# A change to a kernel

A Trainium2 kernel in raw Bass for eight cores. Each change is traced through the code before it is run; then its result is given, and at the end why.

## The inputs

From the reference program:

~~~python
kernel_name = 'mk_seq_preln_d1_jaxref_r4_77cb8c'
_drawn_inputs = setup_inputs
def setup_inputs(seed: int=0):
    np.random.seed(seed)
    _w = jnp.asarray
    def _L0_attn_setup():
        import jax, jax.numpy as jnp
        import numpy as np
        BLOCK = 64
        EPS = 1e-06
        def _silu(x):
            return x * jax.nn.sigmoid(x)
        key = jax.random.key(seed)
        k1, k2, k3, k4 = jax.random.split(key, 4)
        embed_dim, hidden_dim = (512, 512)
        b, n, h = (2, 1024, 16)
        x = jax.random.normal(k1, (b, n, embed_dim), dtype=jnp.float32)
        slope_rate = jax.random.uniform(k2, (h, 1, 1), dtype=jnp.float32, minval=0.01, maxval=1.0)
        W_qkvu = jax.random.normal(k3, (4 * hidden_dim, embed_dim), dtype=jnp.float32) / np.sqrt(embed_dim)
        W_out = jax.random.normal(k4, (embed_dim, hidden_dim), dtype=jnp.float32) / np.sqrt(hidden_dim)
        return {'x': x, 'slope_rate': slope_rate, 'W_qkvu': W_qkvu, 'W_out': W_out}
    _L0_attn_in = _L0_attn_setup()
    def _L0_ffn_setup():
        import jax, jax.numpy as jnp
        import numpy as np
        HIDDEN = 512
        INTER = 1408
        B, S = (2, 512)
        def _ternary(key, shape):
            return jax.random.randint(key, shape, -1, 2).astype(jnp.float32)
        key = jax.random.key(seed)
        ks = jax.random.split(key, 7)
        x = jax.random.normal(ks[0], (B, S, HIDDEN), dtype=jnp.float32)
        gate_w = _ternary(ks[1], (INTER, HIDDEN))
        up_w = _ternary(ks[2], (INTER, HIDDEN))
        down_w = _ternary(ks[3], (HIDDEN, INTER))
        gate_s = jax.random.uniform(ks[4], (INTER,), minval=0.01, maxval=0.1, dtype=jnp.float32)
        up_s = jax.random.uniform(ks[5], (INTER,), minval=0.01, maxval=0.1, dtype=jnp.float32)
        down_s = jax.random.uniform(ks[6], (HIDDEN,), minval=0.01, maxval=0.1, dtype=jnp.float32)
        return {'x': x, 'gate_w': gate_w, 'up_w': up_w, 'down_w': down_w, 'gate_s': gate_s, 'up_s': up_s, 'down_s': down_s}
    _L0_ffn_in = _L0_ffn_setup()
    _d = {'L0_attn_x': _L0_attn_in['x'], 'L0_attn_slope_rate': _L0_attn_in['slope_rate'], 'L0_attn_W_qkvu': _L0_attn_in['W_qkvu'], 'L0_attn_W_out': _L0_attn_in['W_out'], 'L0_ffn_gate_w': _L0_ffn_in['gate_w'], 'L0_ffn_up_w': _L0_ffn_in['up_w'], 'L0_ffn_down_w': _L0_ffn_in['down_w'], 'L0_ffn_gate_s': _L0_ffn_in['gate_s'], 'L0_ffn_up_s': _L0_ffn_in['up_s'], 'L0_ffn_down_s': _L0_ffn_in['down_s']}
    _x0 = _d['L0_attn_x']
    _d['L0_attn_x'] = jax.random.normal(jax.random.fold_in(jax.random.key(seed), 1), (4, 1024, 512), dtype=_x0.dtype)
    del _x0
    return _d
def setup_inputs(seed=0):
    import zlib
    import numpy as np
    out = dict(_drawn_inputs(seed))
    spreads = {}
    factors = {}
    for name, (base, spread) in spreads.items():
        noise = np.random.default_rng([zlib.crc32(name.encode()), seed]).standard_normal(out[name].shape)
        drawn = base * np.exp(spread * noise) if base else spread * noise
        out[name] = jnp.asarray(drawn.astype(out[name].dtype))
    for name, factor in factors.items():
        out[name] = (out[name] * factor).astype(out[name].dtype)
    return out
~~~

## The kernel

This version passes the check below. Parts that the changes do not touch are left out, as marked.

~~~python
from contextlib import ExitStack
import concourse.bass as bass
from concourse import mybir
F32 = mybir.dt.float32
F16 = mybir.dt.float16
BF16 = mybir.dt.bfloat16
I32 = mybir.dt.int32
ALU = mybir.AluOpType
ACT = mybir.ActivationFunctionType
AX_X = mybir.AxisListType.X
P = 128
NCORES = 8
B, T, D = 4, 1024, 512
HALVES = NCORES // B
TOK = T // HALVES
H, DH = 16, 32
HPG = P // DH
HG = H // HPG
DC = D // P
FF = 1408
FC = FF // P
C = 128
NT = TOK // C
HALF = TOK // 2
LN_EPS, RMS_EPS = 1e-5, 1e-6
W_UP = 2.0 ** 15
X_UP = 2.0 ** 10
XW_DOWN = 1.0 / (X_UP * W_UP)
QKV_UP = 2.0 ** 10
PROB_DOWN = 2.0 ** -14
# ... lines 31 to 38 left out
RSQRT_SEED = float(0x5F3759DF)
C_IDENT, C_BLOCK, N_CONST = 0, P, 2 * P
C_NEGREL, C_MASK, C_NEGPOS, C_AHEAD, C_BAND, C_INSIDE, C_NEGDIST = (i * P for i in range(7))
N_SETUP = C_NEGDIST + NT
S_TOK, S_FEAT = 0, H
S_GATE, S_UP = S_FEAT + HG, S_FEAT + HG + FC
N_SMALL = S_UP + FC
BLOCKS = {"k": DC, "v": DC, "q": DC, "u": DC, "o": DC, "gate": FC, "up": FC, "down": FC}
PIECES = ([("k0", "k", 0, 2), ("k1", "k", 2, 1), ("k2", "k", 3, 1), ("v0", "v", 0, 2), ("v1", "v", 2, 2)]
# ... lines 48 to 51 left out
PIECE_NO = {p[0]: n for n, p in enumerate(PIECES)}
GROUPS = [("k", ("k0", "k1", "k2")), ("v", ("v0", "v1")), ("q", ("q",)), ("u", ("u",)), ("o", ("o",))]
# ... lines 54 to 57 left out
MATS = tuple(BLOCKS)
# ... lines 59 to 64 left out
    return sum(PIECES[PIECE_NO[p]][3] if per_block(name) else 1 for p in pieces)
RAW_RING = 3
OWN_RAW = ("up2", "down0", "down1")
IN_RING = [("k0", "k1", "k2"), ("v0", "v1")] + [(p[0],) for p in PIECES if p[1] not in "kv" and p[0] not in OWN_RAW]
RING_NO = {p: n for n, ps in enumerate(IN_RING) for p in ps}
# ... lines 70 to 74 left out
GT_AT, WO_AT, RES_AT, X2_AT = 2, 3, 3, 6
# ... lines 76 to 85 left out
def build_program(nc, x_own, x_pre, w_in, w_down_s, small_in, out):
    OUT_TILES = [(t, 0, D) for t in range(NT - 1)] + [(NT - 1, i * D // 2, (i + 1) * D // 2) for i in range(2)]
    with ExitStack() as ctx:
        def sb(name, shape, dt=F32):
            return ctx.enter_context(nc.sbuf_tensor(name, [P] + shape, dt))
        def sem(name):
            return ctx.enter_context(nc.semaphore(name))
# ... lines 93 to 108 left out
        raw = sb("raw", [RAW_RING, PIECE])
        xa = sb("xa", [NT, D])
# ... lines 111 to 116 left out
        att_h = sb("att_h", [FC * TOK])
# ... lines 118 to 122 left out
        flat = {p: parts(*place[p], [n * D]) for p, _, _, n in PIECES}
        def weight(m, s, i):
            p, _, b0, _ = next(x for x in PIECES if x[1] == m and x[2] <= i < x[2] + x[3])
            return flat[p][s][:, (i - b0) * D:(i - b0 + 1) * D]
        xtp, xto = parts(pre_v, 0, [DC, TOK]), parts(xto_region, 0, [DC, TOK])
# ... lines 128 to 133 left out
        x2, xn2 = xa, xb
        p32 = [att_h[:, 0:1024], gate_region[:, 2 * PIECE:2 * PIECE + 1024]]
        probs = parts(att_h, 1024, [HPG, HG, C])
        decay = att_h[:, 3072:5120]
        q_decay = att_h[:, 5120:5632].rearrange("p (g m) -> p g m", g=HG)
        k32 = att_h[:, 0:2048].rearrange("p (n f) -> p n f", n=NT)
        h_t = parts(att_h, 0, [FC, TOK])
        kd_region = sb("kd_region", [2, D])
        kd32 = [kd_region[:, i, :] for i in range(2)]
        state0 = sb("state0", [HG, P])
        state = [state0] + [xa[:, i, :].rearrange("p (g e) -> p g e", g=HG) for i in range(1, NT)]
        o_sb, u_sb = sb("o_sb", [2, D]), sb("u_sb", [NT, D])
# ... lines 146 to 155 stand in the diff
        w_scale = sb("w_scale", [len(GROUPS), 2])
        inv = sb("inv", [FC + 1])
        sc_out = sb("sc_out", [8])
        unit, sc_gate, sc_up, sc_dn = (sb(n, [FC]) for n in ("unit", "sc_gate", "sc_up", "sc_dn"))
        s_pow = sb("s_pow", [2, FC])
        ss_o, rms = sb("ss_o", [NT]), sb("rms", [5, NT])
# ... lines 162 to 167 left out
        bank_of = {}
        ident = cst[:, C_IDENT:C_IDENT + P]
        block_mask = cst[:, C_BLOCK:C_BLOCK + P]
        KINDS = ("xp", "kp", "vp", "xo", "stp", "ko", "qo", "vo", "kt", "sc", "o", "st", "u", "gt", "wo",
                 "x2", "gu", "dn", "fl", "nm")
        pe = {k: sem(f"pe_{k}") for k in KINDS}
        freed = {k: sem(f"{k}_read") for k in KINDS[:-1]}
        freed["nm"] = pw_ready = sem("pw_ready")
        raw_loaded = [sem(f"raw_loaded{i}") for i in range(RAW_RING)]
# ... lines 177 to 196 stand in the diff
        o_copied, r_ready, g_done = sem("o_copied"), sem("r_ready"), sem("g_done")
        silu_done, h_hi, h_lo, final = sem("silu_done"), sem("h_hi"), sem("h_lo"), sem("final")
        STACK_DMAS = 3 * HPG * 16
        def tile(t):
            return slice(t * C, (t + 1) * C)
        def raw_of(n):
            name, _, _, blocks = PIECES[n]
            if name in OWN_RAW:
                return own_raw[name][:, 0:blocks * D]
            at = PIECES[n][2] * D if PIECES[n][1] in "kv" else 0
            return raw[:, RING_NO[name] % RAW_RING, at:at + blocks * D]
        def raw_sem(n):
            name = PIECES[n][0]
            if name in OWN_RAW:
                return own_loaded[OWN_RAW.index(name)], 16
            r = RING_NO[name]
            if r < 2:
                return first_loaded[name], 16
            return raw_loaded[r % RAW_RING], 16 * (r // RAW_RING + (r % RAW_RING == 2))
        def wait_raw(eng, n):
            eng.wait_ge(*raw_sem(n))
# ... lines 218 to 224 stand in the diff
            def load(piece):
                n = PIECE_NO[piece]
# ... lines 227 to 233 stand in the diff
                sp.wait_ge(low, HG)
                for r, s in enumerate(order):
                    for j in range(HPG):
                        sp.dma_start(dst.rearrange("p (g j) t -> p g j t", j=HPG)[r * DH:(r + 1) * DH, :, j, :],
                                     src[s][j * DH:(j + 1) * DH, :, :]).then_inc(done, 16)
# ... lines 239 to 244 stand in the diff
            sp.dma_start(xb[:], rows(x_own, 0, NT)).then_inc(xo_loaded, 16)
            for piece in ("q", "u", "o", "gate0", "up0"):
                load(piece)
            sp.wait_ge(pe["stp"], 1)
# ... lines 249 to 252 left out
            sp.wait_ge(pe["kt"], NT - 1)
            sp.dma_start(xa[:, 0, :], x_own[0:C, :]).then_inc(res_loaded[0], 16)
            load("gate2")
            sp.wait_ge(inter_done, 1)
            sp.wait_ge(state_decayed, 1)
            sp.dma_start(d_row, w_down_s).then_inc(drow_loaded, 16)
            for t in range(1, NT):
                sp.wait_ge(inter_done, t + 1)
                if t + 1 < NT:
                    sp.wait_ge(state_decayed, t + 1)
                sp.dma_start(xa[:, t, :], x_own[tile(t), :]).then_inc(res_loaded[t], 16)
            sp.wait_ge(pe["vo"], NT)
            sp.wait_ge(pe["u"], NT)
# ... lines 266 to 268 left out
            sp.wait_ge(pe["wo"], NT)
            load("down1")
            for n, (t, a, b) in enumerate(OUT_TILES):
                sp.wait_ge(final, n + 1)
                sp.dma_start(out[t * C:(t + 1) * C, a:b], x2[:, t, a:b]).then_inc(stored, 16)
            sp.wait_ge(stored, 16 * len(OUT_TILES))
        @block.tensor
        def _(te):
# ... lines 277 to 290 left out
            def norms(name):
# ... lines 292 to 295 left out
                nc.tensor.matmul(ps[:, 0:n], ones[:], ss[:, g, 0:n], start=True, stop=True).then_inc(pe["nm"], 1)
# ... lines 297 to 320 left out
            def two_tiles(kind, m):
                banks = claim(kind), claim(kind)
                def run(t, term):
                    s, w = term
                    for c in range(DC):
                        piece = next(p[0] for p in PIECES if p[1] == m and p[2] <= c < p[2] + p[3])
                        if w == 0:
                            te.wait_ge(w_hi, PIECE_NO[piece] + 1)
# ... lines 329 to 334 left out
                te.wait_ge(x_hi, 1)
                run(0, TERMS[0])
                te.wait_ge(freed["xp"], 1)
                run(0, TERMS[2])
                te.wait_ge(x_hi, 2)
                run(1, TERMS[0])
                te.wait_ge(freed["xp"], 2)
# ... lines 342 to 382 left out
            def from_state(c):
                ps = claim("o")
                te.wait_ge(q_dec_done, HG)
# ... lines 386 to 410 left out
            def k_transposes(c):
                te.wait_ge(freed["ko"], HG)
# ... lines 413 to 430 left out
            def look(i):
                pieces = LOOKS[i][0]
                te.wait_ge(looked, sum(len(ps) for ps, _ in LOOKS[:i + 1]))
# ... lines 434 to 451 left out
            te.wait_ge(ones_ready, 1)
            keep_warm(WARM_FIRST)
            te.wait_ge(cst_ready, 1)
# ... lines 455 to 551 left out
            def down(i, terms):
                weights_ready(te, f"down{i}")
                _, _, b0, blocks = PIECES[PIECE_NO[f"down{i}"]]
# ... lines 555 to 561 left out
                            last = nc.tensor.matmul(ps[:, a:b], h_t[s][:, c, tile(t)], weight("down", w, c)[:, a:b],
                                                    start=(c == 0 and n == 0), stop=(c == FC - 1 and n == len(terms) - 1),
                                                    skip_group_check=True)
# ... lines 565 to 574 left out
        def _(act):
            copy = lambda dst, src, **k: nc.scalar.activation(dst, src, ACT.Copy, **k)
            def square(name, pieces=None):
                g = GROUP_NO[name]
                for p in pieces or GROUPS[g][1]:
                    n = PIECE_NO[p]
                    _, m, b0, blocks = PIECES[n]
                    wait_raw(act, n)
                    if m == "down":
                        act.wait_ge(pw_ready, GROUP_NO[f"gu{p[-1]}"] + 1)
                    step = 1 if per_block(name) else blocks
                    for b in range(0, blocks, step):
                        cols = slice(b * D, (b + step) * D)
                        col = b0 + b if m == "down" else blocks * scale_no(p) + b if per_block(name) else GROUPS[g][1].index(p)
                        last = nc.scalar.activation(flat[p][1][:, cols].bitcast(BF16), raw_of(n)[:, cols],
                                                    ACT.Square, accum_out=ss[:, g, col:col + 1],
                                                    scale=unit[:, col:col + 1] if m == "down" else 1.0)
                if p == GROUPS[g][1][-1]:
                    last.then_inc(squares, 1)
            def high(p):
                n, g = PIECE_NO[p], GROUP_OF[p]
                _, m, b0, blocks = PIECES[n]
                act.wait_ge(pw_ready, g + 1)
                if m == "down":
                    for b in range(blocks):
                        last = copy(flat[p][0][:, b * D:(b + 1) * D], raw_of(n)[:, b * D:(b + 1) * D],
                                    scale=sc_dn[:, b0 + b:b0 + b + 1])
                else:
                    last = copy(flat[p][0], raw_of(n), scale=w_scale[:, g, scale_no(p):scale_no(p) + 1])
                last.then_inc(w_hi, 1)
            def x_high(kind, dst, t, done, scale, ps):
                act.wait_ge(pe[kind], t + 1)
                copy(dst[0][:, :, tile(t)], ps[:].rearrange("p (c t) -> p c t", c=DC), scale=scale).then_inc(done, 1)
# ... lines 608 to 613 left out
            def v_high(kind, dst, t, n):
                act.wait_ge(pe[kind], t + 1)
                copy(dst[0][:, t, :], bank_of[kind, t][:], scale=QKV_UP * XW_DOWN).then_inc(v_hi, 1)
            def silu_kp(t):
                act.wait_ge(pe["kp"], t + 1)
                nc.scalar.activation(k32[:, t, :], bank_of["kp", t][:], ACT.Silu, scale=SC_K).then_inc(freed["kp"], 1)
            def silu_own(kind, dst, dst_hi, g, scale, inv_, done):
                act.wait_ge(pe[kind], g + 1)
                nc.scalar.activation(dst[:, g, :], bank_of[kind, g][:], ACT.Silu, scale=scale).then_inc(freed[kind], 1)
                act.wait_ge(freed[kind], g + 1)
                copy(dst_hi[:, g, :], dst[:, g, :], scale=inv_).then_inc(done, 1)
            def p_high(c, half):
                act.wait_ge(freed["sc"], 2 * c + half + 1)
# ... lines 627 to 636 stand in the diff
            def o_out(c):
                act.wait_ge(pe["o"], c + 1)
                if c >= 2:
                    act.wait_ge(pe["gt"], c - 1)
                copy(o_sb[:, c % 2, :], bank_of["o", c][:]).then_inc(o_copied, 1)
# ... lines 642 to 679 stand in the diff
            square("q")
            silu_kp(3)
            square("u")
            v_high("vp", v_pre, 0, 0)
            v_high("vp", v_pre, 1, 1)
# ... lines 685 to 694 left out
            act.wait_ge(pe["xp"], NT)
            act.wait_ge(pe["stp"], 1)
            for g in range(HG):
# ... lines 698 to 700 left out
                if g == 2:
                    act.wait_ge(mask_done, 1)
                    square("gu0", ["gate0"])
            act.wait_ge(pe["xo"], NT)
            act.wait_ge(q_decay_ready, 1)
            for g in range(HG):
                silu_own("qo", q_t, q_parts[0], g, SC_Q, IQ, q_hi)
                if g == 1:
                    act.wait_ge(pe["ko"], HG)
# ... lines 710 to 726 left out
            act.wait_ge(pe["qo"], HG)
            square("gu1", ["gate1"])
            for c in range(NT):
# ... lines 730 to 748 left out
                    p_high(c + 1, 1)
                if c < 2:
                    o_out(c)
                if c == 0:
# ... lines 753 to 760 stand in the diff
            def hidden_high(k):
                half, c = STEPS[k]
                act.wait_ge(freed["gu"], k + 1)
                copy(h_t[0][:, c, half * HALF:(half + 1) * HALF], h32[:, k % 2, :]).then_inc(h_hi, 1)
            for k, (half, c) in enumerate(STEPS):
                act.wait_ge(pe["gu"], k + 1)
                if k >= 2:
                    act.wait_ge(freed["gu"], k - 1)
                nc.scalar.activation(silu_g[:, k % 2, :], bank_of["gu", k][:, 0:HALF], ACT.Silu,
                                     scale=sc_gate[:, c:c + 1]).then_inc(silu_done, 1)
                if k == GT_SPLIT_AT:
# ... lines 772 to 780 stand in the diff
                if k in FFN_SQUARES:
                    square(GROUPS[GROUP_OF[FFN_SQUARES[k][0]]][0], FFN_SQUARES[k])
                for piece in FFN_HIGHS.get(k, ()):
                    high(piece)
            hidden_high(2 * FC - 1)
        @block.vector
        def _(dve):
            ts, tt, stt = nc.vector.tensor_scalar, nc.vector.tensor_tensor, nc.vector.scalar_tensor_tensor
            count = [0]
            def link(ins):
                count[0] += 1
                ins.then_inc(chain, 1)
                dve.wait_ge(chain, count[0])
            def linked(ins):
                count[0] += 1
                ins.then_inc(chain, 1)
                n = count[0]
                yield
                dve.wait_ge(chain, n)
            def in_turn(*chains):
                chains = list(chains)
                while chains:
                    chains = [c for c in chains if next(c, "end") != "end"]
            def rsqrt(y, t, vv):
                yield from linked(ts(y.bitcast(I32), vv.bitcast(I32), -0.5, RSQRT_SEED, ALU.mult, ALU.add))
                for _ in range(3):
# ... lines 807 to 824 stand in the diff
                        last = nc.vector.bn_stats(stats[:, t, :], src[:, t, :])
                    yield from linked(last)
                for t in range(t0, t0 + n):
                    last = nc.vector.bn_aggr(mv[:, t, :], stats[:, t, :])
                yield from linked(last)
                vv, t_, y = (ln_y[:, r, t0:t0 + n] for r in range(3))
                yield from linked(ts(vv, mv[:, t0:t0 + n, 1], LN_EPS, None, ALU.add))
                yield from rsqrt(y, t_, vv)
                if between:
                    between()
                for t in range(t0, t0 + n):
                    ts(dst[:, t, :], src[:, t, :], mv[:, t, 0:1], ln_y[:, 2, t:t + 1], ALU.subtract, ALU.mult).then_inc(done, 1)
            def known(ins):
                ins.then_inc(pw_ready, 1)
            def powers(name):
                g = GROUP_NO[name]
                n = n_norms(g)
                m = 2 if name.startswith("gu") else 1
                wide = m + n if m == 2 else 1
                total, scales = norm[:, 0, 0:m], pw[:, g, 0:m]
                dve.wait_ge(pe["nm"], g + 1)
                norm_ps = bank_of["nm", g]
                if m == 2:
                    yield from linked(ts(norm[:, 0, m:wide], norm_ps[:, 0:n], TINY, None, ALU.max))
                    yield from linked(nc.vector.tensor_reduce(total, norm[:, 0, m:wide].rearrange("p (m b) -> p m b", m=m), axis=AX_X, op=ALU.add))
                elif n > 1:
                    yield from linked(nc.vector.tensor_reduce(total, norm_ps[:, 0:n], axis=AX_X, op=ALU.add))
                    yield from linked(ts(total, total, TINY, None, ALU.max))
                else:
                    yield from linked(ts(total, norm_ps[:, 0:1], TINY, None, ALU.max))
                a, b = norm[:, 0, 0:wide], norm[:, 1, 0:wide]
                yield from linked(ts(b.bitcast(I32), a.bitcast(I32), 0.5, HALF_EXPONENT, ALU.mult, ALU.add))
                yield from linked(ts(pw[:, g, 0:wide].bitcast(I32), b.bitcast(I32), EXPONENT, None, ALU.bitwise_and))
                yield from linked(nc.vector.reciprocal(inv[:, 0:m], scales))
                last = ts(w_scale[:, g, 0:m], inv[:, 0:m], W_UP, None, ALU.mult)
                if name in ("k", "v", "u"):
                    known(last)
                else:
                    yield from linked(last)
# ... lines 864 to 866 left out
            def low(p):
                n, g = PIECE_NO[p], GROUP_OF[p]
                _, m, b0, blocks = PIECES[n]
                dve.wait_ge(w_hi, n + 1)
                if m == "down":
                    for b in range(blocks):
                        cols = slice(b * D, (b + 1) * D)
                        last = stt(flat[p][1][:, cols], raw_of(n)[:, cols], sc_dn[:, b0 + b:b0 + b + 1], flat[p][0][:, cols],
                                   ALU.mult, ALU.subtract)
                else:
                    last = stt(flat[p][1], raw_of(n), w_scale[:, g, scale_no(p):scale_no(p) + 1], flat[p][0], ALU.mult, ALU.subtract)
                last.then_inc(w_lo, 1)
# ... lines 879 to 890 left out
            def look(p):
                i = next(i for i, (ps, _) in enumerate(LOOKS) if p in ps)
                n = LOOKS[i][0].index(p)
                dve.wait_ge(*low_done(p))
# ... lines 895 to 903 left out
            def kd_own_made(c):
# ... lines 905 to 907 left out
                tt(kd32[n % 2].rearrange("p (h d) -> p h d", h=H), bank_of["kt", c][:].rearrange("p (h d) -> p h d", h=H),
                   k_decay[:, NT - 1, :].unsqueeze(2).to_broadcast([P, H, DH]), ALU.mult).then_inc(freed["kt"], 1)
# ... lines 910 to 916 left out
            def weigh(c, half):
                if half == 0:
                    dve.wait_ge(pe["sc"], c + 1)
                    if c == 0:
                        dve.wait_ge(mask_done, 1)
# ... lines 922 to 929 left out
            def kv_add(c):
                dve.wait_ge(pe["st"], c + 1)
                dve.wait_ge(state_decayed, c + 1)
                kv = bank_of["st", c][:].rearrange("p (g e) -> p g e", g=HG)
                for j in range(HPG):
                    rows = slice(j * DH, (j + 1) * DH)
                    last = tt(state[c + 1][rows, :, rows], state[c + 1][rows, :, rows], kv[rows, :, rows], ALU.add)
# ... lines 937 to 945 stand in the diff
                dve.wait_ge(freed["u"], c + 1)
                stt(o_sb[:, c % 2, :], u_sb[:, c, :], rms[:, 3, c:c + 1], o_sb[:, c % 2, :], ALU.mult, ALU.mult).then_inc(g_done, 1)
            def residual(t):
                dve.wait_ge(pe["wo"], t + 1)
                dve.wait_ge(res_loaded[t], 16)
                stt(x2[:, t, :], bank_of["wo", t][:], SC_O, x2[:, t, :], ALU.mult, ALU.add).then_inc(freed["wo"], 1)
                dve.wait_ge(freed["wo"], t + 1)
                link(nc.vector.bn_stats(stats[:, t, :], x2[:, t, :]))
            def key_scales():
                dve.wait_ge(tables_ready, 1)
                yield from linked(ts(IK, w_scale[:, GROUP_NO["k"], 0:1], QKV_UP / W_UP, None, ALU.mult))
                yield from linked(ts(SC_K, pw_of("k"), XW_DOWN, None, ALU.mult))
                ts(k_decay[:], k_decay[:], IK, None, ALU.mult).then_inc(k_decay_ready, 1)
            nc.vector.memset(ones[:], 1.0).then_inc(ones_ready, 1)
# ... lines 960 to 996 stand in the diff
                nc.vector.bn_stats(stats[:, t, :], xb[:, t, :])
            low("v0")
            low("v1")
            for t in range(2, NT):
                last = nc.vector.bn_stats(stats[:, t, :], xb[:, t, :])
# ... lines 1002 to 1008 left out
            in_turn(powers("u"))
            v_low("vp", v_pre, 2, 2)
            x_low("xo", xto, 2, x_hi, 6, X_UP, bank_of["xo", 2])
            x_low("xo", xto, 3, x_hi, 7, X_UP, bank_of["xo", 3])
            low("q")
# ... lines 1014 to 1019 stand in the diff
            link(ts(SIGMA_R, norm[:, 2, 1:2], XW_DOWN * G_UP, None, ALU.mult))
            link(stt(SIGMA2, norm[:, 2, 1:2], 1.0 / D, norm[:, 2, 1:2], ALU.mult, ALU.mult))
            low("u")
            for s, at in enumerate((S_GATE, S_UP)):
                link(ts(s_pow[:, s, :].bitcast(I32), small[:, at:at + FC].bitcast(I32), MAGNITUDE, None, ALU.bitwise_and))
# ... lines 1025 to 1050 left out
            for c in range(1, NT):
# ... lines 1052 to 1062 left out
                if c == 1:
                    p_low(c, 1)
                    low("up0")
                    look("up0")
            x_low("gt", gt, 1, g_hi, 1, 1.0, bank_of["gt", 1])
            residual(0)
# ... lines 1069 to 1075 stand in the diff
            x_low("x2", x2t, 1, x2_hi, 1, X_UP, bank_of["x2", 1])
            low("gate1")
            look("gate1")
            in_turn(gates(3), gate_up_scales(2))
            gated(3)
            residual(2)
            def hidden_low(k):
# ... lines 1083 to 1085 left out
                tt(h_t[1][:, c, tok], h32[:, k % 2, :], h_t[0][:, c, tok], ALU.subtract).then_inc(h_lo, 1)
            for k, (half, c) in enumerate(STEPS):
# ... lines 1088 to 1094 left out
                for piece in FFN_LOOKS.get(k, ()):
                    low(piece)
                    look(piece)
                if k >= 1:
                    hidden_low(k - 1)
                if k == GT_SPLIT_AT:
# ... lines 1101 to 1107 stand in the diff
                if k == DOWN_POWERS_AT:
                    in_turn(powers("down"))
                    link(ts(sc_dn[:], unit[:], w_scale[:, GROUP_NO["down"], 0:1], None, ALU.mult))
                    dve.wait_ge(drow_loaded, 16)
                    known(ts(d_row, d_row, pw_of("down"), 1.0 / (H_UP * W_UP), ALU.mult, ALU.mult))
# ... lines 1113 to 1119 left out
            for n, (t, a, b) in enumerate(OUT_TILES):
# ... lines 1121 to 1124 left out
                tt(y, bank_of["dn", n][:, a:b], d_row[:, a:b], ALU.mult).then_inc(freed["dn"], 1)
                dve.wait_ge(freed["dn"], n + 1)
                tt(x2[:, t, a:b], x2[:, t, a:b], y, ALU.add).then_inc(final, 1)
        @block.gpsimd
        def _(pool):
            mul = lambda out_, a, b: nc.gpsimd.tensor_tensor(out_, a, b, ALU.mult)
            iota = lambda at, pattern, n, base, per_row: nc.gpsimd.iota(
                setup[:, at:at + n], pattern=pattern, base=base, channel_multiplier=per_row, allow_small_or_imprecise_dtypes=True)
            iota(C_AHEAD, [[1, P]], P, 0, -1).then_inc(grids_ready, 1)
# ... lines 1134 to 1147 stand in the diff
                sub(kd[1][:, n % NT, :], kd32[n % 2], kd[0][:, n % NT, :]).then_inc(kd_lo, 1)
            def p_low(c):
                pool.wait_ge(p_hi, 2 * c + 2)
                sub(probs[1][:, 2:4].rearrange("p a g m -> p (a g m)"), p32[1],
                    probs[0][:, 2:4].rearrange("p a g m -> p (a g m)")).then_inc(p_lo[1], 1)
            def kd_made(t):
                pool.wait_ge(freed["kp"], t + 1)
                if t >= 2:
# ... lines 1156 to 1161 stand in the diff
            pool.wait_ge(xn_ready, 2 * NT)
            kd_low(0)
            kd_made(2)
            kd_low(1)
            kd_made(3)
            kd_low(2)
            kd_low(3)
            pool.wait_ge(decay_ready, 1)
# ... lines 1170 to 1172 left out
            last.then_inc(mask_done, 1)
            pool.wait_ge(q_decay_ready, 1)
            for g in range(HG):
                pool.wait_ge(q_lo, g + 1)
                q = q_t[:, g, :].rearrange("p (n m) -> p n m", n=NT)
                mul(q, q, q_decay[:, g, :].unsqueeze(1).to_broadcast([P, NT, C])).then_inc(q_dec_done, 1)
            def state_decay(c):
                if c == 0:
                    pool.wait_ge(pe["kt"], NT - 1)
                    pool.wait_ge(k_lo, HG)
                    pool.wait_ge(state_ready, 1)
                else:
                    pool.wait_ge(freed["st"], c)
                mul(state[c + 1][:], state[c][:], chunk_decay[:].unsqueeze(2).to_broadcast([P, HG, P])).then_inc(state_decayed, 1)
            kd_low(NT)
# ... lines 1188 to 1194 stand in the diff
                pool.wait_ge(pool_chain, steps_done[0])
            def gates(c):
                pool.wait_ge(freed["o"], c + 1)
                ts = nc.gpsimd.tensor_scalar
                vv, t, y, r, half = (rms[:, k, c:c + 1] for k in range(5))
# ... lines 1200 to 1215 left out
def kernel(L0_attn_x, L0_attn_slope_rate, L0_attn_W_qkvu, L0_attn_W_out, L0_ffn_gate_w, L0_ffn_up_w, L0_ffn_down_w,
# ... lines 1217 to 1219 left out
    from concourse.bass_utils import run_bass_kernel_spmd
    def feature_rows(w):
        w = np.asarray(w)
        return w.T.reshape(-1, P, w.shape[0]).transpose(1, 0, 2)
    def flat(w):
# ... lines 1225 to 1235 stand in the diff
    small[:, S_TOK:S_TOK + H] = slope
    small[:, S_FEAT:S_FEAT + HG] = np.repeat(slope.reshape(HG, HPG).T, DH, axis=0)
    small[:, S_GATE:S_GATE + FC] = np.asarray(L0_ffn_gate_s).reshape(FC, P).T
    small[:, S_UP:S_UP + FC] = np.asarray(L0_ffn_up_s).reshape(FC, P).T
    arrays["small_in"] = small
    in_maps = []
    for core in range(NCORES):
        b, half = divmod(core, HALVES)
        own = np.ascontiguousarray(x[b, half * TOK:(half + 1) * TOK])
        pre = np.ascontiguousarray(x[b, :TOK]) if half else np.zeros((TOK, D), x.dtype)
        in_maps.append({"x_own": own, "x_pre": pre, **arrays})
    nc = bacc.Bacc("TRN2", target_bir_lowering=False, num_devices=NCORES)
# ... lines 1248 to 1253 stand in the diff
~~~

## The check

Each version is built for the chip and then run in the instruction-level simulator with its race detector on. The run must end, and the outputs must be finite and agree with the reference within bounds. A version can fail by a data race, a semaphore race, a deadlock, NaN or inf, wrong values, a read of memory that it has not written, or a refusal by the build. The simulator fills memory that was never written with NaN and refuses most reads of bytes that still belong to an earlier tile.

## Change 1, to the kernel above

~~~diff
--- before.py
+++ after.py
@@ -146,10 +146,10 @@
         silu_g, h32 = (kd_region[:, i, :].rearrange("p (n t) -> p n t", n=2) for i in range(2))
         d_row = state0[:].rearrange("p g e -> p (g e)")
         cst, small = sb("cst", [N_CONST]), sb("small", [N_SMALL])
-        ones, warm = sb("ones", [P]), sb("warm", [1])
+        ones = sb("ones", [P])
         setup = gate_region[:, 2 * PIECE:2 * PIECE + N_SETUP]
         k_decay, chunk_decay = sb("k_decay", [NT, H]), sb("chunk_decay", [HG])
-        stats, mv, ln_y, ln2 = sb("stats", [NT, 6]), sb("mv", [NT, 2]), sb("ln_y", [3, NT]), sb("ln2", [5, NT])
+        stats, mv, ln_y = sb("stats", [NT, 6]), sb("mv", [NT, 2]), sb("ln_y", [3, NT])
         ss = sb("ss", [len(GROUPS), FC])
         norm = sb("norm", [3, FC + 1])
         pw = sb("pw", [len(GROUPS), 10])
@@ -177,20 +177,20 @@
         first_loaded = {p: sem(f"{p}_loaded") for ps in IN_RING[:2] for p in ps}
         xp_loaded = [sem("xp_loaded0"), sem("xp_loaded1")]
         xo_loaded, small_loaded = sem("xo_loaded"), sem("small_loaded")
-        grids_ready, cst_ready, decay_args = sem("grids_ready"), sem("cst_ready"), sem("decay_args")
+        grids_ready, cst_ready, setup_ready = sem("grids_ready"), sem("cst_ready"), sem("setup_ready")
         res_loaded = [sem(f"res_loaded{t}") for t in range(NT)]
         drow_loaded = sem("drow_loaded")
         own_loaded = [sem(f"{p}_loaded") for p in OWN_RAW]
         k_stacked, q_stacked, stored = sem("k_stacked"), sem("q_stacked"), sem("stored")
-        ones_ready, args_ready, tables_ready, mask_done = sem("ones_ready"), sem("args_ready"), sem("tables_ready"), sem("mask_done")
-        decay_ready, q_decay_ready = sem("decay_ready"), sem("q_decay_ready")
+        ones_ready, tables_ready, mask_done = sem("ones_ready"), sem("tables_ready"), sem("mask_done")
+        decay_ready, q_table_ready, q_decay_ready = sem("decay_ready"), sem("q_table_ready"), sem("q_decay_ready")
         squares = sem("squares")
-        w_hi, w_lo = sem("w_hi"), sem("w_lo")
+        w_hi, w_lo, k0_low = sem("w_hi"), sem("w_lo"), sem("k0_low")
         looked = sem("looked")
         chain, pool_chain = sem("chain"), sem("pool_chain")
         xn_ready, xn2_ready, x_hi, x2_hi, g_hi = sem("xn_ready"), sem("xn2_ready"), sem("x_hi"), sem("x2_hi"), sem("g_hi")
         kd_done, kd_hi, kd_lo, v_hi = sem("kd_done"), sem("kd_hi"), sem("kd_lo"), sem("v_hi")
-        norm2_ready, pre_norm_ready, own_grids = sem("norm2_ready"), sem("pre_norm_ready"), sem("own_grids")
+        own_grids = sem("own_grids")
         k_hi, k_lo, q_hi, q_lo = sem("k_hi"), sem("k_lo"), sem("q_hi"), sem("q_lo")
         p_hi, p_lo, p_used = sem("p_hi"), [sem("p_lo0"), sem("p_lo1")], sem("p_used")
         k_decay_ready, q_dec_done, inter_done, state_decayed, state_ready = sem("k_decay_ready"), sem("q_dec_done"), sem("inter_done"), sem("state_decayed"), sem("state_ready")
@@ -218,7 +218,7 @@
         def weights_ready(eng, piece):
             eng.wait_ge(*low_done(piece))
         def low_done(piece):
-            return w_lo, PIECE_NO[piece] + 1
+            return (k0_low, 1) if piece == "k0" else (w_lo, PIECE_NO[piece])
         block = ctx.enter_context(nc.Block())
         @block.sync
         def _(sp):
@@ -227,7 +227,7 @@
                 _, m, b0, blocks = PIECES[n]
                 if piece in RING_NO and RING_NO[piece] >= RAW_RING:
                     sp.wait_ge(*low_done(IN_RING[RING_NO[piece] - RAW_RING][-1]))
-                sp.dma_start(raw_of(n), w_in[m][:, b0 * D:(b0 + blocks) * D]).then_inc(raw_sem(n)[0], 16)
+                sp.dma_start(raw_of(n), w_in[piece]).then_inc(raw_sem(n)[0], 16)
             def rows(x, t0, n):
                 return x[t0 * C:(t0 + n) * C, :].rearrange("(t p) f -> p t f", p=P)
             def stack(src, dst, order, done, low):
@@ -239,6 +239,7 @@
             sp.dma_start(xa[:, 0:2, :], rows(x_pre, 0, 2)).then_inc(xp_loaded[0], 16)
             for piece in ("k0", "k1", "k2"):
                 load(piece)
+            sp.dma_start(small[:], small_in).then_inc(small_loaded, 16)
             sp.dma_start(xa[:, 2:4, :], rows(x_pre, 2, 2)).then_inc(xp_loaded[1], 16)
             load("v0")
             load("v1")
@@ -627,10 +628,6 @@
                 if c >= 1:
                     act.wait_ge(p_used if half == 0 else pe["o"], c)
                 copy(probs[0][:, 2 * half:2 * half + 2].rearrange("p a g m -> p (a g m)"), p32[half]).then_inc(p_hi, 1)
-            def second_normed(t):
-                act.wait_ge(norm2_ready, t + 1)
-                nc.scalar.activation(xn2[:, t, :], x2[:, t, :], ACT.Identity, bias=ln2[:, 4, t:t + 1],
-                                     scale=ln2[:, 2, t:t + 1]).then_inc(xn2_ready, 1)
             def u_out(c):
                 act.wait_ge(pe["u"], c + 1)
                 copy(u_sb[:, c, :], bank_of["u", c][:]).then_inc(freed["u"], 1)
@@ -642,38 +639,41 @@
                 act.wait_ge(o_copied, c + 1)
                 nc.scalar.activation(bank_of["o", c][:], o_sb[:, c % 2, :], ACT.Square,
                                      accum_out=ss_o[:, c:c + 1]).then_inc(freed["o"], 1)
-            def pre_normed(t):
-                act.wait_ge(pre_norm_ready, t + 1)
-                nc.scalar.activation(xa[:, t, :], xa[:, t, :], ACT.Identity, bias=ln2[:, 4, t:t + 1],
-                                     scale=ln2[:, 2, t:t + 1]).then_inc(xn_ready, 1)
-            act.dma_start(small[:], small_in).then_inc(small_loaded, 16)
-            act.wait_ge(args_ready, 1)
-            nc.scalar.activation(k_decay[:], k_decay[:], ACT.Exp)
-            nc.scalar.activation(chunk_decay[:], chunk_decay[:], ACT.Exp)
-            nc.scalar.activation(q_decay, q_decay, ACT.Exp).then_inc(tables_ready, 1)
-            act.wait_ge(decay_args, 1)
-            nc.scalar.activation(decay, decay, ACT.Exp).then_inc(decay_ready, 1)
-            square("k", ["k0"])
-            pre_normed(0)
-            pre_normed(1)
-            square("k", ["k1", "k2"])
-            act.wait_ge(ones_ready, 1)
-            nc.scalar.activation(warm[:], ones[:, 0:1], ACT.Silu)
+            slope_tok, slope_feat = small[:, S_TOK:S_TOK + H], small[:, S_FEAT:S_FEAT + HG]
+            def decay_heads(heads):
+                for h in heads:
+                    g, j = divmod(h, HPG)
+                    at = (j * HG + g) * C
+                    last = nc.scalar.activation(decay[:, at:at + C], setup[:, C_NEGREL:C_NEGREL + C], ACT.Exp,
+                                                scale=slope_tok[:, h:h + 1])
+                return last
+            square("k", ["k0", "k1"])
+            act.wait_ge(small_loaded, 16)
+            act.wait_ge(own_grids, 2)
+            for n in range(NT):
+                nc.scalar.activation(k_decay[:, n, :], slope_tok, ACT.Exp, scale=setup[:, C_NEGDIST + n:C_NEGDIST + n + 1])
+            nc.scalar.activation(chunk_decay[:], slope_feat, ACT.Exp, scale=-float(C)).then_inc(tables_ready, 1)
+            square("k", ["k2"])
             x_high("xp", xtp, 0, x_hi, X_UP, bank_of["xp", 0])
             for piece in ("k0", "k1", "k2"):
                 high(piece)
             x_high("xp", xtp, 1, x_hi, X_UP, bank_of["xp", 1])
             square("v", ["v0"])
             square("v", ["v1"])
-            pre_normed(2)
+            act.wait_ge(setup_ready, 1)
+            decay_heads(range(H // 2))
+            x_high("xp", xtp, 2, x_hi, X_UP, bank_of["xp", 2])
+            x_high("xp", xtp, 3, x_hi, X_UP, bank_of["xp", 3])
+            decay_heads(range(H // 2, H)).then_inc(decay_ready, 1)
+            for g in range(HG):
+                last = nc.scalar.activation(q_decay[:, g, :], setup[:, C_NEGPOS:C_NEGPOS + C], ACT.Exp, scale=slope_feat[:, g:g + 1])
+            last.then_inc(q_table_ready, 1)
+            high("v0")
+            high("v1")
+            act.wait_ge(*low_done("k0"))
             act.wait_ge(k_decay_ready, 1)
             silu_kp(0)
-            x_high("xp", xtp, 2, x_hi, X_UP, bank_of["xp", 2])
             silu_kp(1)
-            pre_normed(3)
-            x_high("xp", xtp, 3, x_hi, X_UP, bank_of["xp", 3])
-            high("v0")
-            high("v1")
             silu_kp(2)
             kd_high(0)
             kd_high(1)
@@ -753,8 +753,6 @@
                     square("gu1", ["up1"])
             act.wait_ge(pe["o"], NT)
             act.wait_ge(inter_done, NT)
-            second_normed(0)
-            second_normed(1)
             x_high("x2", x2t, 0, x2_hi, X_UP, bank_of["x2", 0])
             x_high("x2", x2t, 1, x2_hi, X_UP, bank_of["x2", 1])
             square("gu2", ["up2"])
@@ -772,9 +770,6 @@
                     x_high("gt", gt, 3, g_hi, 1.0, bank_of["gt", 3])
                 if k >= 1:
                     hidden_high(k - 1)
-                if k == RES_AT:
-                    second_normed(2)
-                    second_normed(3)
                 if k == X2_AT:
                     x_high("x2", x2t, 2, x2_hi, X_UP, bank_of["x2", 2])
                     x_high("x2", x2t, 3, x2_hi, X_UP, bank_of["x2", 3])
@@ -807,18 +802,6 @@
                     yield from linked(tt(t, y, y, ALU.mult))
                     yield from linked(stt(t, t, -0.5, vv, ALU.mult, ALU.mult))
                     yield from linked(stt(y, t, 1.5, y, ALU.add, ALU.mult))
-            def rsqrt_column(y, t, vv, half):
-                yield from linked(ts(half, vv, -0.5, None, ALU.mult))
-                yield from linked(ts(y.bitcast(I32), vv.bitcast(I32), -0.5, RSQRT_SEED, ALU.mult, ALU.add))
-                for _ in range(3):
-                    yield from linked(ts(t, y, y, half, ALU.mult, ALU.mult))
-                    yield from linked(ts(y, t, 1.5, y, ALU.add, ALU.mult))
-            def scale_and_shift(t, done):
-                yield from linked(nc.vector.bn_aggr(mv[:, t, :], stats[:, t, :]))
-                vv, t_, y, half, shift = (ln2[:, r, t:t + 1] for r in range(5))
-                yield from linked(ts(vv, mv[:, t, 1:2], LN_EPS, None, ALU.add))
-                yield from rsqrt_column(y, t_, vv, half)
-                ts(shift, mv[:, t, 0:1], y, -1.0, ALU.mult, ALU.mult).then_inc(done, 1)
             def layer_norm(src, dst, t0, n, done, measured=False, between=None):
                 if not measured:
                     for t in range(t0, t0 + n):
@@ -937,9 +920,9 @@
                 last.then_inc(freed["st"], 1)
             def gates(c):
                 dve.wait_ge(freed["o"], c + 1)
-                vv, t, y, r, half = (rms[:, k, c:c + 1] for k in range(5))
+                vv, t, y, r = (rms[:, k, c:c + 1] for k in range(4))
                 yield from linked(ts(vv, ss_o[:, c:c + 1], SIGMA2, RMS_EPS, ALU.mult, ALU.add))
-                yield from rsqrt_column(y, t, vv, half)
+                yield from rsqrt(y, t, vv)
                 ts(r, y, SIGMA_R, None, ALU.mult).then_inc(r_ready, 1)
             def gated(c):
                 dve.wait_ge(r_ready, c + 1)
@@ -960,37 +943,25 @@
             grid = lambda at: setup[:, at:at + P]
             dve.wait_ge(grids_ready, 1)
             ts(grid(C_NEGREL), grid(C_AHEAD), 0.0, -1.0, ALU.max, ALU.mult)
-            link(ts(grid(C_MASK), grid(C_AHEAD), 0.0, PROB_DOWN, ALU.is_ge, ALU.mult))
+            ts(grid(C_MASK), grid(C_AHEAD), 0.0, PROB_DOWN, ALU.is_ge, ALU.mult).then_inc(setup_ready, 1)
             dve.wait_ge(grids_ready, 2)
             link(ts(grid(C_INSIDE), grid(C_BAND), -0.5, None, ALU.is_gt))
             stt(block_mask, grid(C_BAND), DH - 0.5, grid(C_INSIDE), ALU.is_lt, ALU.mult)
             ts(ident, grid(C_AHEAD), 0.0, None, ALU.is_equal).then_inc(cst_ready, 1)
-            slope_tok = small[:, S_TOK:S_TOK + H]
-            dve.wait_ge(small_loaded, 16)
-            for j in range(HPG):
-                last = tt(decay[:, j * 512:(j + 1) * 512].rearrange("p (g m) -> p g m", g=HG),
-                          slope_tok.rearrange("p (g j) -> p j g", j=HPG)[:, j, :].unsqueeze(2).to_broadcast([P, HG, C]),
-                          grid(C_NEGREL).unsqueeze(1).to_broadcast([P, HG, C]), ALU.mult)
-            last.then_inc(decay_args, 1)
-            def pre_stats(t):
-                link(nc.vector.bn_stats(stats[:, t, :], xa[:, t, :]))
             dve.wait_ge(xp_loaded[0], 16)
-            pre_stats(0)
-            pre_stats(1)
-            in_turn(scale_and_shift(0, pre_norm_ready), scale_and_shift(1, pre_norm_ready))
+            in_turn(layer_norm(xa, xa, 0, 2, xn_ready))
             in_turn(powers("k"))
             x_low("xp", xtp, 0, x_hi, 0, X_UP, bank_of["xp", 0])
-            low("k0")
             dve.wait_ge(xp_loaded[1], 16)
-            pre_stats(2)
+            for t in range(2, NT):
+                last = nc.vector.bn_stats(stats[:, t, :], xa[:, t, :])
+            link(last)
             x_low("xp", xtp, 1, x_hi, 1, X_UP, bank_of["xp", 1])
-            in_turn(scale_and_shift(2, pre_norm_ready), key_scales())
             low("k1")
             low("k2")
-            pre_stats(3)
+            in_turn(layer_norm(xa, xa, 2, 2, xn_ready, True), key_scales())
+            in_turn(powers("v"))
             x_low("xp", xtp, 2, x_hi, 2, X_UP, bank_of["xp", 2])
-            in_turn(scale_and_shift(3, pre_norm_ready))
-            in_turn(powers("v"))
             x_low("xp", xtp, 3, x_hi, 3, X_UP, bank_of["xp", 3])
             dve.wait_ge(xo_loaded, 16)
             for t in range(2):
@@ -1014,6 +985,7 @@
             v_low("vp", v_pre, 3, 3)
             link(ts(IQ, w_scale[:, GROUP_NO["q"], 0:1], QKV_UP / W_UP, None, ALU.mult))
             link(ts(F_Q, IQ, O_UP / QKV_UP ** 3, None, ALU.mult))
+            dve.wait_ge(q_table_ready, 1)
             ts(q_decay, q_decay, F_Q, None, ALU.mult).then_inc(q_decay_ready, 1)
             link(tt(norm[:, 2, 0:1], pw_of("q"), pw_of("k"), ALU.mult))
             link(stt(norm[:, 2, 1:2], norm[:, 2, 0:1], 1.0 / O_UP, pw_of("v"), ALU.mult, ALU.mult))
@@ -1069,7 +1041,7 @@
             gated(2)
             residual(1)
             dve.wait_ge(inter_done, NT)
-            in_turn(scale_and_shift(0, norm2_ready), scale_and_shift(1, norm2_ready))
+            in_turn(layer_norm(x2, xn2, 0, 2, xn2_ready, True))
             read_look(0)
             x_low("gt", gt, 2, g_hi, 2, 1.0, bank_of["gt", 2])
             x_low("x2", x2t, 0, x2_hi, 0, X_UP, bank_of["x2", 0])
@@ -1101,7 +1073,7 @@
                     x_low("gt", gt, 3, g_hi, 3, 1.0, bank_of["gt", 3])
                 if k == RES_AT:
                     residual(3)
-                    in_turn(scale_and_shift(2, norm2_ready), scale_and_shift(3, norm2_ready))
+                    in_turn(layer_norm(x2, xn2, 2, 2, xn2_ready, True))
                 if k == X2_AT:
                     x_low("x2", x2t, 2, x2_hi, 2, X_UP, bank_of["x2", 2])
                     x_low("x2", x2t, 3, x2_hi, 3, X_UP, bank_of["x2", 3])
@@ -1134,14 +1106,6 @@
             iota(C_BAND, [[-DH, HPG], [0, DH]], P, 0, 1).then_inc(grids_ready, 1)
             iota(C_NEGDIST, [[C, NT]], NT, 1 - TOK, 1).then_inc(own_grids, 1)
             iota(C_NEGPOS, [[-1, P]], P, -1, 0).then_inc(own_grids, 1)
-            pool.wait_ge(own_grids, 2)
-            pool.wait_ge(small_loaded, 16)
-            slope_tok, slope_feat = small[:, S_TOK:S_TOK + H], small[:, S_FEAT:S_FEAT + HG]
-            mul(k_decay[:], slope_tok.unsqueeze(1).to_broadcast([P, NT, H]),
-                setup[:, C_NEGDIST:C_NEGDIST + NT].unsqueeze(2).to_broadcast([P, NT, H]))
-            nc.gpsimd.tensor_scalar(chunk_decay[:], slope_feat, -float(C), 1.0, ALU.mult, ALU.mult)
-            mul(q_decay, slope_feat.unsqueeze(2).to_broadcast([P, HG, C]),
-                setup[:, C_NEGPOS:C_NEGPOS + C].unsqueeze(1).to_broadcast([P, HG, C])).then_inc(args_ready, 1)
             sub = lambda out_, a, b: nc.gpsimd.tensor_tensor(out_, a, b, ALU.subtract)
             def kd_low(n):
                 pool.wait_ge(kd_hi, n + 1)
@@ -1156,6 +1120,12 @@
                     pool.wait_ge(kd_lo, t - 1)
                 mul(kd32[t % 2].rearrange("p (h d) -> p h d", h=H), k32[:, t, :].rearrange("p (h d) -> p h d", h=H),
                     k_decay[:, t, :].unsqueeze(2).to_broadcast([P, H, DH])).then_inc(kd_done, 1)
+            scaled = att_h[:, 0:2 * D]
+            pool.wait_ge(pw_ready, 1)
+            nc.gpsimd.tensor_scalar(scaled, raw_of(PIECE_NO["k0"]), w_scale[:, 0, 0:1], 1.0, ALU.mult, ALU.mult).then_inc(pool_chain, 1)
+            pool.wait_ge(pool_chain, 1)
+            pool.wait_ge(w_hi, PIECE_NO["k0"] + 1)
+            sub(flat["k0"][1], scaled, flat["k0"][0]).then_inc(k0_low, 1)
             pool.wait_ge(k_decay_ready, 1)
             kd_made(0)
             kd_made(1)
@@ -1188,7 +1158,7 @@
             kd_low(NT + 1)
             kd_low(NT + 2)
             state_decay(0)
-            steps_done = [0]
+            steps_done = [1]
             def link(ins):
                 steps_done[0] += 1
                 ins.then_inc(pool_chain, 1)
@@ -1225,11 +1195,12 @@
         return np.ascontiguousarray(w).reshape(P, -1)
     x = np.asarray(L0_attn_x)
     w_qkvu = np.asarray(L0_attn_W_qkvu)
-    arrays = {f"w_{m}": flat(feature_rows(w_qkvu[i * D:(i + 1) * D])) for i, m in enumerate("qkvu")}
-    arrays["w_o"] = flat(feature_rows(L0_attn_W_out))
+    whole = {m: flat(feature_rows(w_qkvu[i * D:(i + 1) * D])) for i, m in enumerate("qkvu")}
+    whole["o"] = flat(feature_rows(L0_attn_W_out))
     for m, w in (("gate", L0_ffn_gate_w), ("up", L0_ffn_up_w)):
-        arrays[f"w_{m}"] = flat(feature_rows(w).reshape(P, DC, FC, P).transpose(0, 2, 1, 3))
-    arrays["w_down"] = flat(feature_rows(L0_ffn_down_w))
+        whole[m] = flat(feature_rows(w).reshape(P, DC, FC, P).transpose(0, 2, 1, 3))
+    whole["down"] = flat(feature_rows(L0_ffn_down_w))
+    arrays = {f"w_{p}": np.ascontiguousarray(whole[m][:, b0 * D:(b0 + n) * D]) for p, m, b0, n in PIECES}
     arrays["down_s"] = np.ascontiguousarray(np.broadcast_to(np.asarray(L0_ffn_down_s), (P, D)))
     slope = np.asarray(L0_attn_slope_rate).reshape(H)
     small = np.zeros((P, N_SMALL), x.dtype)
@@ -1248,6 +1219,6 @@
     aps = {n: nc.dram_tensor(n, a.shape, mybir.dt.from_np(a.dtype), kind="ExternalInput").ap()
            for n, a in in_maps[0].items()}
     out = nc.dram_tensor("out", (TOK, D), F32, kind="ExternalOutput").ap()
-    build_program(nc, aps["x_own"], aps["x_pre"], {m: aps[f"w_{m}"] for m in MATS}, aps["down_s"], aps["small_in"], out)
+    build_program(nc, aps["x_own"], aps["x_pre"], {p[0]: aps[f"w_{p[0]}"] for p in PIECES}, aps["down_s"], aps["small_in"], out)
     r = run_bass_kernel_spmd(nc, in_maps, core_ids=list(range(NCORES)))
     return np.stack([np.asarray(r.results[i]["out"]) for i in range(NCORES)]).reshape(B, T, D)
~~~

### Trace

1. The diff in order.
- SBUF: `warm` and `ln2` go.
- Semaphores: `setup_ready`, `q_table_ready` and `k0_low` are new; `decay_args`, `args_ready`, `norm2_ready` and `pre_norm_ready` go.
- `low_done` gives `(k0_low, 1)` for k0 and `(w_lo, PIECE_NO[piece])` for the rest.
- SP: `load` reads `w_in[piece]`; `small` moves to SP's queue.
- ACT: the `Identity` normalisations go; the decay tables become `Exp` with a per-partition scale; `high("v0")` and `high("v1")` move before `silu_kp(0)`.
- DVE: `rsqrt_column` and `scale_and_shift` go; `layer_norm` is used on `xa` and `x2`; `low("k0")` goes; `powers("v")` moves before `x_low("xp", ..., 2, ...)`.
- Pool: the decay arguments go; a two-step low part of k0 goes through `att_h[:, 0:1024]`; `steps_done` starts at 1.
- Host: one array per piece.

2. Who writes the table inputs? `k_decay[:, n, :]` reads `small` after `small_loaded >= 16` and `C_NEGDIST` after `own_grids >= 2`, which both Pool iotas raise. Slice n = 0 uses column `C_NEGDIST`, n = 3 column `C_NEGDIST + 3`. The value is exp(slope × negative distance), the old product then exponent. `chunk_decay` gets scale -128. `tables_ready` rides the last of these ACT instructions, and `key_scales` waits for it before scaling `k_decay`. Covered.

3. `decay_heads`: head h = 0 gives g = 0, j = 0, offset 0; h = 5 gives g = 1, j = 1, offset (4 + 1) × 128 = 640; h = 15 gives offset 15 × 128 = 1920, ending at 2048, the size of `decay`. The old layout put j at stride 512 and g at 128, the same. It reads `C_NEGREL` after `setup_ready`; that increment is on the following DVE instruction, the mask, and the Trainium skill's PSUM page gives VectorE a strict FIFO queue. `decay_ready` rides head 15.

4. `q_decay` is written for g = 0..3 by ACT, and `q_table_ready` rides the last. DVE now has `dve.wait_ge(q_table_ready, 1)` before its in-place multiply. It reads `C_NEGPOS`, covered by `own_grids >= 2`, and `slope_feat`, covered by `small_loaded`. Closed by that wait.

5. Is the new Pool block legal, and are its inputs present? `scaled` is SBUF, `raw_of(k0)` is SBUF, `w_scale[:, 0, 0:1]` is a [P, 1] scalar; no PSUM operand. `pw_ready >= 1` comes from `known(last)` in `powers("k")`, and that `last` writes `w_scale`. The raw bytes are loaded by then, since `powers("k")` follows the norm matmul, which follows the squares of k0. Between the two Pool steps there is `pool.wait_ge(pool_chain, 1)`, and `w_hi >= 1` protects `flat["k0"][0]`. Starting `steps_done` at 1 keeps later waits one higher, matching the extra increment.

6. Does `scaled` collide in `att_h`? Columns 0 to 1024 are `k32` tiles 0 and 1. `silu_kp(0)` writes columns 0 to 512, but ACT first runs `act.wait_ge(*low_done("k0"))`, which is `k0_low >= 1`, incremented by the subtraction that reads `scaled`. `decay` begins at 3072 and `q_decay` at 5120. No overlap is left open here.

7. `w_lo` values: k0 no longer increments it, so DVE's order k1, k2, v0, v1, q gives 1, 2, 3, 4, 5; `PIECE_NO` is 1, 2, 3, 4, 5. Each wait has the right number for its own piece.

8. Does every reader of a raw slot still hold off its reuse? `IN_RING` is (k0, k1, k2), (v0, v1), (q), (u) and so on, with `RAW_RING = 3`. So u has `RING_NO` 3 and lands in slot 3 % 3 = 0, where k0 occupied columns 0 to 1024. Piece u has `DC` = 4 blocks if it is whole, as `("u", ("u",))` in `GROUPS` says, so it writes columns 0 to 2048 of slot 0, over k0, k1 and k2.
`load("u")` waits `low_done(IN_RING[0][-1])`, that is `low_done("k2")`, now `(w_lo, 2)`. Before the change `w_lo >= 3` also meant DVE had finished k0, earlier in its queue. Now `w_lo >= 2` says only that DVE finished k1 and k2.

9. Does something else order Pool's read of raw k0 before that load? Pool's reader is `nc.gpsimd.tensor_scalar(scaled, raw_of(PIECE_NO["k0"]), ...)`, whose completion raises `pool_chain`, waited on by Pool alone, and then `k0_low`.
- SP's printed stream: the `xa`, k, `small`, `xa`, v0, v1 and `xb` transfers, then q (ring 2, no wait), then u. No `k0_low` wait stands on it.
- DVE up to `low("k2")`: `powers("k")`, `x_low` for xp 0, the `xp_loaded[1]` wait, statistics, `x_low` for xp 1, then `low("k1")`, which waits `w_hi >= 2`, and `low("k2")`, which waits `w_hi >= 3`. None needs `k0_low`.
- ACT reaches `w_hi` 3 from `high("k2")`, which waits `pw_ready`; its own `k0_low` wait stands later, after `high("v1")`.
- PE feeds DVE here only with the norm and the first two xp transposes. In `two_tiles`, `x_hi` 1 and 2 and `freed["xp"]` 1 and 2 are waited for, so those transposes precede the k products that need k0's low part. PE's full order is left out, but nothing shown makes the transposes depend on `k0_low`.
So DMA u can write slot 0, columns 0 to 1024, with no chain from Pool's read to it. Pool's second step reads `scaled`, not raw, so only the first read is exposed. In the usual timing Pool finishes first, since DVE still has two low parts to run after `w_hi` 3, but that is timing and no semaphore.

10. The layer norms: `layer_norm(xa, xa, 0, 2, xn_ready)` measures, links, then writes each tile in place; tiles 2 and 3 use `measured=True` after their linked statistics. `xn_ready` still totals 4 + 4 = `2 * NT`. For `x2`, tiles 0 and 1 have their statistics from the linked `residual`, and `inter_done` is waited for first. `gates` on DVE uses `rsqrt` with four rows of `rms`.

11. Could moving `powers("v")` ahead of `x_low` xp 2 on DVE block? It waits `pe["nm"] >= 2`, which needs the v squares; ACT issues those before `x_high` xp 2. Where PE places the v norm is in left-out lines, so this does not decide.

12. Host: `w_{p}` holds columns b0·D to (b0 + n)·D, the range `load` used to slice, so shapes match.

13. The one break that follows from printed lines is step 8: the ring's release of slot 0 no longer covers k0's reader, which moved from DVE to Pool. It holds on every schedule as a missing order, and a detector that follows semaphores should report u's load against Pool's read of raw k0. The values would probably come out right. The remaining risk to this forecast is an ordering in PE's unseen lines. A data race is expected.

Verdict before the run: it fails with a data race (chance of passing: 21 in 100).

### Result

The version failed with a data race.

~~~text
RaceCondition: Single-core race (core 0)
WRITE(raw) without proper synchronization with prior op READ(raw) which is Pool instruction #10, but this WRITE is only synchronized with Pool instructions through #9. The current op is SDMA packets on HWDGE queue of SP (qSPDynamicHW) engines 0,1,2,3,4,5,6,7,8,9,10,11,12,13,14,15 (#10 on engine 0).
Prior Instruction I-3870 :  PL TensorScalarPtr wait:S[pw_ready]>=1 out=[dt.float32@att_h_set:[[5632, 128], [1, 1024]]] in=[dt.float32@raw_set:[[6144, 128], [1, 1024]], dt.float32@w_scale_set:[[18, 128], [1, 1]], 1] op0=AluOpType.mult reverse0=False op1=AluOpType.mult reverse1=False apply_transpose=False is_tensor_scalar_addr=False is_scalar_tensor_tensor=False is_tensor_tensor_scan=False negate_second_output=False  update:S[pool_chain]++1
Current Instruction I-63 :  SP DMACopy wait:S[w_lo]>=2 out=[dt.float32@raw_set:[[6144, 128], [1, 2048]]] in=[dt.float32@w_u_set:[[2048, 128], [1, 2048]]] queue=qSPDynamicHW mode=Copy oob_is_err=True cce_op=AluOpType.bypass single_packet=False ant_dge_precooked=True  update:S[raw_loaded0]+=16
~~~

## Trying a fix

Steps 8 and 9 found this fault: Pool instruction #10 reads columns 0 to 1024 of `raw`, and u's load waits only for `S[w_lo]>=2`. The release must also include `k0_low`; waiting for every piece of the old ring entry supplies it at the only place that reuses a slot.

~~~diff
--- before.py
+++ after.py
@@ -227,5 +227,6 @@
                 _, m, b0, blocks = PIECES[n]
                 if piece in RING_NO and RING_NO[piece] >= RAW_RING:
-                    sp.wait_ge(*low_done(IN_RING[RING_NO[piece] - RAW_RING][-1]))
+                    for old in IN_RING[RING_NO[piece] - RAW_RING]:
+                        sp.wait_ge(*low_done(old))
                 sp.dma_start(raw_of(n), w_in[piece]).then_inc(raw_sem(n)[0], 16)
             def rows(x, t0, n):
~~~

For u the waits become `k0_low >= 1`, `w_lo >= 1` and `w_lo >= 2`. Pool raises `k0_low` after its own wait on `pool_chain`, so the raw read is ordered before the load. Pool needs only `pw_ready` and `w_hi` for k0, neither of which depends on u, so no cycle is visible. No count or buffer changes. A second fault in left-out PE lines or overlapping weight places remains possible. Chance of passing: 84 in 100.

The patched version passed the check.

The run confirms that the new waits remove the reported race and let all eight cores finish correctly; the patched version was not run on a chip. The patch cures the fault: u's load now waits for `k0_low`. It keeps the change whole, but u's load now also waits for Pool's subtraction, which does not read `raw`. The try's "must also include `k0_low`" is stricter than the fault needs: `pool_chain >= 1`, raised by the multiplication that reads `raw`, would order that read before the load too. The added `w_lo >= 1` is already implied by `w_lo >= 2`. "Pool needs only" two semaphores omits `pool_chain`, which Pool raises itself.

## Why change 1 failed

The rule, from the code and the message, is that a ring slot may be refilled only after every reader of its old bytes has finished. Before the change the release of slot 0 was `w_lo >= 3`. DVE raised that count for k0, k1 and k2 alike, so it could not be met without k0.

A chip can be harmed too: the Trainium skill's architecture page says engines synchronise only through semaphores, and a late Pool read would take u's weights. How often is not run.

The trace in hindsight. The forecast was right. Step 8 decided it, with the ring arithmetic and the `w_lo` count, and step 9 followed the other engines for a hidden order. Step 9 rested partly on left-out lines (PE's order, the body of `x_low`); its remark that Pool usually finishes first is a guess about timing, not run. The result settles step 13's doubt: nothing in the unseen lines ordered the two accesses. Step 11's question about PE's placement of the v norm is answered for the simulator only, by the patched version, which keeps that order and passed.

To carry over. When one reader of a shared ring slot moves to another engine and a new semaphore, recheck every wait that releases the slot: a count on the last piece covers the earlier ones only while they raise that same count in order, or while something else orders their readers before the refill.
